# A change to a kernel

A Trainium2 kernel in raw Bass. Each change is traced through the code before it is run; then its result is given, and at the end why.

## The inputs

The reference program's inputs, by name, type and shape:

~~~text
x: float32 [2, 64, 1024]
ctx_4096: float32 [2, 1024, 1024]
L0_xattn_x1_scale: float32 [1]
L0_xattn_x1_zp: float32 [1]
L0_xattn_x2_scale: float32 [1]
L0_xattn_x2_zp: float32 [1]
L0_attn_in_proj_w: float32 [18560, 1024]
L0_attn_conv_w: float32 [10240, 1, 4]
L0_attn_conv_b: float32 [10240]
L0_attn_dt_bias: float32 [128]
L0_attn_A_log: float32 [128]
L0_attn_D: float32 [128]
L0_attn_norm_w: float32 [8192]
L0_attn_out_proj_w: float32 [1024, 8192]
L0_ffn_base_W: float32 [1024, 1024]
L0_ffn_router_W: float32 [8, 1024]
L0_ffn_lora_A: float32 [8, 1024, 16]
L0_ffn_lora_B: float32 [8, 16, 1024]
L1_xattn_W_lin1: float32 [128, 512]
L1_xattn_b_lin1: float32 [128]
L1_xattn_W_lin2: float32 [128, 512]
L1_xattn_b_lin2: float32 [128]
L1_xattn_W_conv1: float32 [64, 128]
L1_xattn_W_conv2: float32 [128, 128]
L1_xattn_W_conv3: float32 [64, 256]
L1_attn_weight: float32 [1024, 1024]
L1_attn_mask: int32 [1024, 1024]
L1_ffn_w12: float32 [2048, 1024]
L1_ffn_b12: float32 [2048]
L1_ffn_w3: float32 [1024, 1024]
L1_ffn_b3: float32 [1024]
~~~

## The kernel

This version passes the check below. Parts that the changes do not touch are left out, as marked.

~~~python
from contextlib import ExitStack
import concourse.bass as bass
from concourse import mybir
F32 = mybir.dt.float32
F16 = mybir.dt.float16
BF16 = mybir.dt.bfloat16
I32 = mybir.dt.int32
ALU = mybir.AluOpType
ACT = mybir.ActivationFunctionType
AX = mybir.AxisListType.X
P = 128
B, L, D = 2, 64, 1024
T = B * L
KC = D // P
HALF = 512
# ... lines 16 to 20 left out
NH, HD, NG, NS, CK = 128, 64, 8, 128, 4
DIN = NH * HD
GH = NH // NG
GB = DIN // NG // P
NBLK = DIN // P
NE, RANK = 8, 16
ER = NE * RANK
N = 1024
C = 64
NM = 4
WIN = 10
NHEAD = 4
CH = C // NHEAD
NT = N // P
BITS = 10
def fcopy(ap, dims, offset=0):
    return bass.AP(tensor=ap.tensor, offset=ap.offset + offset, ap=[list(ap.ap[0])] + [list(d) for d in dims])
class Kit:
    def __init__(self, nc, ctx):
        self.nc, self.ctx = nc, ctx
    def sb(self, name, shape, dt, ctx=None):
# ... lines 42 to 54 stand in the diff
    v.wait_ge(n.stat, n.stats(2))
    nc.vector.bn_aggr(k.mv[:, :], k.bn[:, :, :]).then_inc(n.stat, 1)
    v.wait_ge(n.std, n.stds)
    nc.vector.reciprocal(k.rstd[:, :], k.std[:, :]).then_inc(n.stat, 1)
    v.wait_ge(n.stat, n.stats(4))
    for i in range(2):
        cols = slice(i * HALF, (i + 1) * HALF)
# ... lines 62 to 92 left out
        sc = k.sb("scales", [P, 4], F32, ctx)
# ... lines 94 to 100 left out
        s_x, s_sc, s_co = k.sem("q_x_in"), k.sem("q_scales_in"), k.sem("q_coords_in")
        s_ctx = [k.sem(f"q_ctx_in{i}") for i in range(BUFS)]
        s_const, s_const0 = k.sem("q_const"), k.sem("q_const0")
# ... lines 104 to 106 left out
        s_ct = k.sem("q_coords_turned")
# ... lines 108 to 237 left out
    def __init__(self, nc, v, k, w, s_key, s_ext, s_allmax):
        self.nc, self.v, self.k, self.w = nc, v, k, w
        self.s_key, self.s_ext, self.s_allmax = s_key, s_ext, s_allmax
        self.done = 0
        self.flat = lambda kind, i: w.q[:, kind, i].rearrange("p v b t -> p (v b t)")
        self.xyz = k.coord[:, :].rearrange("p (b c t) -> p (b c) t", b=B, c=3)
# ... lines 244 to 248 left out
        vec, w = self.nc.vector, self.w
# ... lines 250 to 252 left out
        vec, w, link = self.nc.vector, self.w, self.link
# ... lines 254 to 272 left out
        vec, link = self.nc.vector, self.link
        X = [self.flat(1, i) for i in range(3)]
# ... lines 275 to 287 left out
        vec, w, link = self.nc.vector, self.w, self.link
        X = [self.flat(1, i) for i in range(3)]
# ... lines 290 to 292 left out
        link(vec.scalar_tensor_tensor(out=t1, in0=X[2], scalar=1, in1=X[2], op0=SHR, op1=XOR))
# ... lines 294 to 305 left out
        link(vec.scalar_tensor_tensor(out=key, in0=axis(0), scalar=2, in1=axis(2), op0=SHL, op1=OR))
        link(vec.scalar_tensor_tensor(out=key, in0=axis(1), scalar=1, in1=key, op0=SHL, op1=OR))
        top_bit = 1 << (3 * BITS - 1)
        link(vec.tensor_scalar(w.spread[:, 0:NM * B * NT], w.key[:, :], top_bit, 1, AND, SHL))
        link(vec.scalar_tensor_tensor(out=self.k.keys[:, :].bitcast(I32), in0=w.key[:, :], scalar=top_bit,
                                      in1=w.spread[:, 0:NM * B * NT], op0=XOR, op1=OR))
# ... lines 312 to 315 left out
def stage_mixer(nc, k, dr):
    TP = L + CK - 1
    NPAR = CK + 3
    G0 = 5
    with ExitStack() as ctx:
        sb = lambda name, shape, dt=F32: k.sb(name, shape, dt, ctx)
        xpad = sb("xpad", [P, GB, B, TP])
# ... lines 323 to 329 stand in the diff
        BT, CT = sb("BT", [P, NG, T]), sb("CT", [P, NG, T])
        gm = sb("gm", [P, NG, L])
        par, parg = sb("par", [P, NG, GB * NPAR]), sb("parg", [P, GB, NPAR])
# ... lines 333 to 336 left out
        tri_le, tri_gt, tri_s = sb("tri_le", [P, L]), sb("tri_gt", [P, T]), sb("tri_s", [P, P])
        ones = sb("ones_col", [P, 1])
# ... lines 339 to 349 left out
        w.rows = sb("w_rows", [P, NM * B * NT])
        sem = lambda name: k.sem(f"m_{name}")
        s_par, s_const, s_const0 = sem("params_in"), sem("const"), sem("const0")
# ... lines 353 to 360 left out
        s_rhs, s_seg, s_dec, s_M = sem("seg_rhs"), sem("seg"), sem("decay"), sem("M")
        s_xT, s_xs, s_Y, s_z = sem("x_turned"), sem("xs"), sem("Y"), sem("z")
        s_pg, s_y, s_ysq, s_yn = sem("parg"), sem("y"), sem("ysq"), sem("yn")
# ... lines 364 to 366 left out
        keyd = nc.dram_tensor("keys_scratch", [NM * B, N], F32).ap()
        ps = k.ps
# ... lines 369 to 412 left out
        def _(pe):
# ... lines 414 to 455 left out
            def group(g, first):
# ... lines 457 to 476 left out
                if first:
# ... lines 478 to 494 stand in the diff
            out_projection(NG - 1)
            hold_clock(nc, k, 0, 2 * HOLD)
        @block.scalar
        def _(act):
# ... lines 499 to 502 left out
            act.wait_ge(s_proj, 1)
# ... lines 504 to 510 stand in the diff
                                         ps[:, bank, :].rearrange("p (j t) -> p j t", t=T)[:, :, b * L:(b + 1) * L])
                ins.then_inc(s_evac, 1)
            def silu(dst, half, c):
                act.wait_ge(s_cv, 16 * c)
                nc.scalar.activation(dst, xc[:, 4 * half:4 * half + 4, :], ACT.Silu).then_inc(s_silu, 1)
# ... lines 516 to 526 left out
                nc.scalar.activation(gstd[:, :], ps[:, 4, 0:1], ACT.Sqrt, bias=k.eps[:, 0:1], scale=1.0 / (GB * P)).then_inc(s_std, 1)
# ... lines 528 to 534 stand in the diff
                if not first:
# ... lines 536 to 566 left out
        def _(v):
# ... lines 568 to 640 left out
            def after_out(g, first=False):
# ... lines 642 to 647 left out
                for c in range(2):
                    cols = slice(c * HALF, (c + 1) * HALF)
                    vec.scalar_tensor_tensor(out=k.x[:, cols], in0=ps[:, 6 + c, :], scalar=grs[:, 0:1], in1=k.x[:, cols],
                                             op0=ALU.mult, op1=ALU.add).then_inc(s_xup, 1)
            def group(g, first):
# ... lines 653 to 656 left out
                for h in range(2):
                    v.wait_ge(s_evac, 4 * g + G0 + h + 1)
                    v.wait_ge(s_silu, 2 * g + 3 + h)
# ... lines 660 to 676 stand in the diff
                    v.wait_ge(s_xT, 2 * g + h + 1)
                    vec.tensor_tensor(xs[:, h * HALF:(h + 1) * HALF].rearrange("p (a d) -> p a d", d=HD),
                                      ps[:, 2 + h, :].rearrange("p (a d) -> p a d", d=HD),
                                      fcopy(dt_tok[:, bass.ds(g * GH + 8 * h, 8)], [[1, 8], [0, HD]]), ALU.mult).then_inc(s_xs, 1)
# ... lines 681 to 684 left out
# ... lines 685 to 692 stand in the diff
# ... lines 693 to 700 left out
        def _(pool):
            gp = nc.gpsimd
            gp.memset(tri_le[:, :], 1.0).then_inc(s_const0, 1)
            gp.memset(tri_gt[:, :], 0.0).then_inc(s_const0, 1)
# ... lines 705 to 725 stand in the diff
                else:
                    pool.wait_ge(s_seg, g)
                gp.tensor_tensor(seg_rhs[:, :, :], fcopy(adt_tok[:, bass.ds(g * GH, GH)], [[1, GH], [0, L]]),
                                 fcopy(tri_le[:, :], [[0, GH], [1, L]]), ALU.mult).then_inc(s_rhs, 1)
            def load_keys(g, first):
# ... lines 731 to 733 left out
                row = keyd[bass.ds(g, 1), :]
# ... lines 735 to 755 left out
            row = P // 4
            for q in range(4):
                pool.dma_start(bass.AP(tensor=keyd.tensor, offset=keyd.offset + q * row, ap=[[P, row], [row * P, 2], [1, row]]),
# ... lines 759 to 764 stand in the diff
# ... lines 765 to 770 left out
        sb = lambda name, shape, dt=F32: k.sb(name, shape, dt, ctx)
        prob, nmax, esum, ersum = sb("prob", [P, NE]), sb("nmax", [P, 1]), sb("esum", [P, 1]), sb("ersum", [P, 1])
        gt, eq, before = sb("gt", [P, NE, NE]), sb("eq", [P, NE, NE]), sb("before", [P, NE, NE])
        place, wsel = sb("place", [P, NE]), sb("wsel", [P, NE])
        mid, midT = sb("mid", [P, ER]), sb("midT", [P, T])
        sem = lambda name: k.sem(f"e_{name}")
        s_c, s_lr, s_base, s_exp, s_r = sem("const"), sem("logits"), sem("base"), sem("exp"), sem("route")
        s_mt, s_mc, s_out, s_x = sem("mid_turned"), sem("mid_copied"), sem("out"), sem("x")
        n = Norm(k, 2)
        ps = k.ps
# ... lines 781 to 852 left out
def stage_sparse_linear_and_ffn(nc, k, dr, out):
    MB = D // P
    with ExitStack() as ctx:
        sb = lambda name, shape, dt=F32: k.sb(name, shape, dt, ctx)
# ... lines 857 to 859 left out
        sem = lambda name: k.sem(f"f_{name}")
        s_w12 = [sem(f"w12_in{i}") for i in range(4)]
        s_b, s_c = sem("bias_in"), sem("const")
        s_sp, s_x, s_up, s_gate, s_x4, s_out, s_fin, s_store = (sem(i) for i in ("sparse", "x", "up", "gate", "x4", "out", "fin", "stored"))
        n5, n6 = Norm(k, 4), Norm(k, 5)
        ps = k.ps
# ... lines 866 to 927 left out
        def _(v):
# ... lines 929 to 944 left out
            for c in range(2):
                cols = slice(c * HALF, (c + 1) * HALF)
                v.wait_ge(s_out, c + 1)
                nc.vector.tensor_tensor(k.x[:, cols], ps[:, 6 + c, :], k.x[:, cols], ALU.add).then_inc(s_fin, 1)
STEP, TRIO = 24, 3
STEPS = -(-N // STEP)
LEAD = WIN // 2
ROWS = TRIO * WIN
COLS = STEP * WIN
LASTN = N - LEAD - (STEPS - 1) * STEP + LEAD
# ... lines 955 to 960 stand in the diff
FIRST = 2 * PHASES
# ... lines 962 to 972 stand in the diff
        self.fsg = sb("sorted_rows", [P, NT, 2 * P])
        self.W = N + WIN - 1 - LEAD
# ... lines 975 to 986 stand in the diff
        self.OT = [sb(f"OT{u}", [P, 2, B, COLS]) for u in range(2)]
        self.step_sems = [k.sem(f"c_{i}") for i in ("X", "scores", "max", "shifted", "exp", "den", "P", "P_high", "P_low", "P_turned",
                                                    "X_turned", "X_rows", "PV", "O", "H", "reduced")]
# ... lines 990 to 1018 stand in the diff
        def placed(it, ph):
            before = (layer - 1) * (STEPS - STEPS // 2 if ph % 2 == 0 else STEPS // 2)
# ... lines 1021 to 1035 stand in the diff
                body(it, lambda lag, it=it: (it - lag, (it - lag) % PHASES))
# ... lines 1037 to 1041 left out
        inside = lambda it: not isinstance(it, int) or 0 <= it < STEPS
# ... lines 1043 to 1048 stand in the diff
            sp.dma_start(c.blin[:, :], dr[f"b_lin{layer}"]).then_inc(s_w, 16)
            if layer == 1:
# ... lines 1051 to 1057 stand in the diff
            def place(it, ph):
# ... lines 1059 to 1067 left out
        def _(pe):
# ... lines 1069 to 1071 left out
            else:
                for i in range(2):
# ... lines 1074 to 1098 stand in the diff
                    i = b * NM + m
                    if i >= 2:
                        pe.wait_ge(s_row, row0 + i - 1)
                    for t in range(NT):
                        pe.wait_ge(s_perm, perm0 + i * NT + t + 1)
                        for pt in range(NT):
                            for s in range(2):
                                mm = nc.tensor.matmul(ps[:, i % 2, pt * C:(pt + 1) * C], c.perm[:, t % PERMS, pt * P:(pt + 1) * P],
# ... lines 1107 to 1112 stand in the diff
                        g = (b * 2 + a) * 2 + half
                        if g >= 2:
                            pe.wait_ge(s_sc, sc0 + g - 1)
                        for j in range(4):
                            mm = nc.tensor.transpose(ps[:, 2 + half, j * P:(j + 1) * P], c.fsg[:, 4 * half + j, a * P:(a + 1) * P], k.ident[:, :])
                        mm.then_inc(s_st, 1)
# ... lines 1119 to 1125 stand in the diff
                u = ph % 2
# ... lines 1127 to 1129 left out
                X = c.X[u]
# ... lines 1131 to 1152 left out
            def weighted_rows(it, ph):
# ... lines 1154 to 1159 left out
                XR, PT = c.XR[ph], c.PT[ph % 2]
# ... lines 1161 to 1168 left out
            def linear(it, ph):
# ... lines 1170 to 1175 left out
                centre = c.fcl[:, :] if last else c.f16[:, bass.ds(it * STEP + LEAD, STEP)]
                centre = fcopy(centre, [[1, STEP], [0, WIN]])
# ... lines 1178 to 1184 stand in the diff
                            mm = nc.tensor.matmul(ps[half, 7, 0:COLS], c.WN[:, a, b, half], OT[:, a, b, :], start=False, stop=a == 1)
# ... lines 1186 to 1192 stand in the diff
                                              stop=a == 1, skip_group_check=True)
# ... lines 1194 to 1202 left out
            if layer == 2:
                pe.wait_ge(c.conv3_in, 16 * (1 + B))
                pe.wait_ge(s_sub, t0 + STEPS)
                for half in range(2):
                    cols = slice(half * HALF, (half + 1) * HALF)
# ... lines 1208 to 1213 left out
        def _(act):
# ... lines 1215 to 1230 stand in the diff
                    act.wait_ge(s_ord, ord0 + NT * (i + 1))
                    if b and m == 0:
# ... lines 1233 to 1238 stand in the diff
                        act.wait_ge(s_st, st0 + g + 1)
                        sc.copy(c.fsT[:, a * B + b, half * HALF:(half + 1) * HALF], ps[:, 2 + half, :]).then_inc(s_sc, 1)
# ... lines 1241 to 1275 left out
        def _(v):
            vec = nc.vector
            if layer == 1:
                norm_vector(nc, v, k, n)
# ... lines 1280 to 1291 stand in the diff
                    vec.tensor_copy(c.WN[:, :, b, at:at + O], ps[:, 6, 0:2 * O].rearrange("p (a o) -> p a o", a=2)).then_inc(s_wc, 1)
                vec.tensor_copy(c.cb[:, :], ps[:, 6, 3 * P:3 * P + 1]).then_inc(s_wc, 1)
# ... lines 1294 to 1332 stand in the diff
                v.wait_ge(s_H, t0 + it + 1)
                last = isinstance(it, int) and it == STEPS - 1
                cols = LASTN * WIN if last else COLS
# ... lines 1336 to 1375 left out
            def step(it, lagged):
                reduce(*lagged(REDUCE_LAG))
# ... lines 1378 to 1383 stand in the diff
                vec.bn_aggr(c.mvb[:, b, :], c.stats[:, b, :, :].rearrange("p s w -> p (s w)")).then_inc(s_end, 1)
            v.wait_ge(s_end, nb)
            vec.tensor_scalar(c.shift[:, 0:nb], c.mvb[:, 0:nb, 0], c.cb[:, 0:1], c.cb[:, 0:1], ALU.add, ALU.subtract).then_inc(s_end, 1)
# ... lines 1387 to 1395 left out
            v.wait_ge(s_end, 3 * nb + 2)
# ... lines 1397 to 1457 stand in the diff
                if not inside(it):
# ... lines 1459 to 1487 left out
            def low_part(it, ph):
                if not inside(it):
                    return
                PP = c.PP[ph % 2]
# ... lines 1492 to 1496 left out
                low_part(*lagged(0))
# ... lines 1498 to 1503 stand in the diff
        res = c.fsg[:, 0:NT // 2, :].rearrange("p t d -> p (t d)")
        stats, mv, std, rs = sb("o_stats", [P, 2, 6]), sb("o_mv", [P, 2]), sb("o_std", [P, 1]), sb("o_rs", [P, 1])
        sem = lambda name: k.sem(f"o_{name}")
        s_h, s_st, s_std, s_x = (sem(i) for i in ("h", "stat", "std", "x"))
        ps = k.ps
        block = ctx.enter_context(nc.Block())
        @block.tensor
        def _(pe):
            for half in range(2):
                cols = slice(half * HALF, (half + 1) * HALF)
# ... lines 1514 to 1558 left out
    conv = np.concatenate([a["L0_attn_conv_w"][:, 0, :], a["L0_attn_conv_b"][:, None]], axis=1)
# ... lines 1560 to 1575 left out
    for layer, perm in ((1, (2, 0, 3, 1)), (2, (1, 3, 0, 2))):
# ... lines 1577 to 1586 left out
def build(nc, dr, out):
    with ExitStack() as ctx:
# ... lines 1589 to 1591 left out
        k.hT = k.sb("hT", [P, KC, T], F32)
        k.ident = k.sb("ident", [P, P], F32)
# ... lines 1594 to 1603 left out
        k.rank = k.sb("rank", [P, NM * B * NT], F32)
        k.msum = k.sb("msum", [P, KC * 32], F32)
        k.ring_in = [k.sem(f"ring_in{i}") for i in range(6)]
        k.norm_stat, k.norm_std, k.norm_turned, k.norm_copied = (k.sem(f"norm_{i}") for i in ("stat", "std", "turned", "copied"))
# ... lines 1608 to 1613 stand in the diff
            stage_mixer(nc, k, dr)
            stage_lora_experts(nc, k)
        k.wt = k.sb("wt", [P, KC, D], F32)
        k.w3 = k.sb("w3", [P, D // P, D], F32)
        k.wt_in, k.w3_in = k.sem("wt_in"), k.sem("w3_in")
        stage_point_cloud(nc, k, dr)
        stage_sparse_linear_and_ffn(nc, k, dr, out)
def kernel(**inputs):
# ... lines 1622 to 1626 left out
    dr = {n: nc.dram_tensor(f"in_{n}", a.shape, mybir.dt.from_np(a.dtype), kind="ExternalInput").ap() for n, a in arrays.items()}
# ... lines 1628 to 1631 left out
~~~

## The check

Each version is built for the chip and then run in the instruction-level simulator with its race detector on. The run must end, and the outputs must be finite and agree with the reference within bounds. A version can fail by a data race, a semaphore race, a deadlock, NaN or inf, wrong values, a read of memory that it has not written, or a refusal by the build. The simulator fills memory that was never written with NaN and refuses most reads of bytes that still belong to an earlier tile.

## Change 1, to the kernel above

~~~diff
--- before.py
+++ after.py
@@ -42,13 +42,14 @@
         return (ctx or self.ctx).enter_context(self.nc.sbuf_tensor(name, shape, dt))
     def sem(self, name):
         return self.ctx.enter_context(self.nc.semaphore(name))
+SPLIT_NORM = 3
 class Norm:
     def __init__(self, k, nth):
         self.stat, self.std, self.turned, self.copied = k.norm_stat, k.norm_std, k.norm_turned, k.norm_copied
         self.stats = lambda count: 6 * nth + count
         self.stds = nth + 1
         self.turns = lambda count: 2 * nth - 2 + count
-        self.copies = 2 * nth
+        self.copies = 2 * nth if nth < SPLIT_NORM else 2 * nth - 2
 def norm_statistics(nc, k, n, half):
     nc.vector.bn_stats(k.bn[:, half, :], k.x[:, half * HALF:(half + 1) * HALF]).then_inc(n.stat, 1)
 def norm_vector(nc, v, k, n):
@@ -323,7 +324,7 @@
         xc = sb("xc", [P, GB, T])
         xsil, sgate = sb("xsil", [P, GB, T]), sb("sgate", [P, GB, T])
         decay = sb("decay", [P, GH, L])
-        MT = sb("MT", [P, GH, T])
+        MT = sb("MT", [P, GH, L])
         seg_rhs = sb("seg_rhs", [P, GH, L])
         xs = sb("xs", [P, GH * HD])
         z, y, ysq, yn = (sb(f"y_{i}", [P, GB, T]) for i in "zysn")
@@ -478,17 +479,19 @@
                     pe.wait_ge(s_gm, 1)
                 else:
                     out_projection(g - 1)
-                pe.wait_ge(s_M, 2 * g + 2)
+                pe.wait_ge(s_M, g + 1)
                 pe.wait_ge(s_xs, 2 * g + 2)
                 if not first:
                     pe.wait_ge(s_z, 8 * g)
                     pe.wait_ge(s_std, g)
+                nc.tensor.matmul(ps[0:HD, 4, 0:1], xs[:, 0:HD], ones[:, :], start=True, stop=True)
                 for h in range(GH):
-                    j = h // 2
-                    mm = nc.tensor.matmul(ps[h % 2 * HD:(h % 2 + 1) * HD, 4 + j // 4, j % 4 * T:(j % 4 + 1) * T],
-                                          xs[:, h * HD:(h + 1) * HD], MT[:, h, :], start=True, stop=True)
+                    for b in range(B):
+                        rows = slice(b * L, (b + 1) * L)
+                        mm = nc.tensor.matmul(ps[h % 2 * HD:(h % 2 + 1) * HD, 4 + b, h // 2 * L:(h // 2 + 1) * L],
+                                              xs[rows, h * HD:(h + 1) * HD], MT[rows, h, :], start=True, stop=True)
                 mm.then_inc(s_Y, 1)
-            pe.wait_ge(s_const, 10)
+            pe.wait_ge(s_const, 9)
             group(0, True)
             with pe.Fori(1, NG) as g:
                 group(g, False)
@@ -504,7 +507,7 @@
             nc.scalar.activation(dtr[:, :], ps[:, 0, 0:T], ACT.Identity, bias=hp[:, 0:1]).then_inc(s_evac, 1)
             act.wait_ge(s_dt, 1)
             nc.scalar.activation(dte[:, :], dta[:, :], ACT.Exp, scale=-1.0).then_inc(s_dte, 1)
-            act.wait_ge(s_const, 10)
+            act.wait_ge(s_const, 9)
             def pad(bank, half):
                 for b in range(B):
                     ins = nc.scalar.copy(xpad[:, 4 * half:4 * half + 4, b, CK - 1:TP],
@@ -528,7 +531,7 @@
             def decays(g, first):
                 act.wait_ge(s_seg, g + 1)
                 if not first:
-                    act.wait_ge(s_M, 2 * g)
+                    act.wait_ge(s_M, g)
                 nc.scalar.activation(decay[:, :, :].rearrange("p h l -> p (h l)"),
                                      ps[:, 2:4, :].rearrange("p a c -> p (a c)"), ACT.Exp).then_inc(s_dec, 1)
             def group(g, first):
@@ -660,17 +663,14 @@
                     convolve(h, lambda i, c: parg[:, 4 * h + i, c:c + 1], 2 * g + 4 + h)
                 if first:
                     v.wait_ge(s_gp, 1)
-                    v.wait_ge(s_const, 10)
+                    v.wait_ge(s_const, 9)
                     vec.tensor_tensor(gm[:, :, :], ps[:, 4, :].rearrange("p (g l) -> p g l", g=NG), fcopy(tri_le[:, :], [[0, NG], [1, L]]),
                                       ALU.mult).then_inc(s_gm, 1)
                     v.wait_ge(s_gm, 1)
                 v.wait_ge(s_dec, g + 1)
                 if not first:
                     v.wait_ge(s_Y, g)
-                for b in range(B):
-                    tok = slice(b * L, (b + 1) * L)
-                    vec.tensor_tensor(MT[tok, :, b * L:(b + 1) * L], decay[tok, :, :],
-                                      fcopy(gm[tok, bass.ds(g, 1), :], [[0, GH], [1, L]]), ALU.mult).then_inc(s_M, 1)
+                vec.tensor_tensor(MT[:, :, :], decay[:, :, :], fcopy(gm[:, bass.ds(g, 1), :], [[0, GH], [1, L]]), ALU.mult).then_inc(s_M, 1)
                 if first:
                     keys.transform(range(BITS - 4, BITS - 6, -1))
                 for h in range(2):
@@ -685,8 +685,9 @@
                 if not first:
                     v.wait_ge(s_y, 2 * g)
                 for j in range(GB):
-                    vec.scalar_tensor_tensor(out=z[:, j, :], in0=xsil[:, j, :], scalar=parg[:, j, CK + 1:CK + 2],
-                                             in1=ps[:, 4 + j // 4, j % 4 * T:(j % 4 + 1) * T], op0=ALU.mult, op1=ALU.add).then_inc(s_z, 1)
+                    by_batch = lambda x: x[:, j, :].rearrange("p (b l) -> p b l", b=B)
+                    vec.scalar_tensor_tensor(out=by_batch(z), in0=by_batch(xsil), scalar=parg[:, j, CK + 1:CK + 2],
+                                             in1=ps[:, 4:6, j * L:(j + 1) * L], op0=ALU.mult, op1=ALU.add).then_inc(s_z, 1)
             group(0, True)
             keys.transform(range(BITS - 6, 0, -1))
             keys.finish()
@@ -705,21 +706,20 @@
             gp.memset(tri_s[:, :], 1.0).then_inc(s_const0, 1)
             gp.memset(ones[:, :], 1.0).then_inc(s_const, 1)
             gp.memset(xpad[:, :, :, :], 0.0).then_inc(s_const, 1)
-            gp.memset(MT[:, :, :], 0.0).then_inc(s_const, 1)
             pool.wait_ge(s_const0, 3)
             gp.affine_select(out=tri_s[:, :], in_=tri_s[:, :], compare_op=ALU.is_gt, fill=0.0, base=0,
                              pattern=[[-1, P]], channel_multiplier=1).then_inc(s_const, 1)
-            pool.wait_ge(s_const, 4)
+            pool.wait_ge(s_const, 3)
             for b in range(B):
                 rows, cols = slice(b * L, (b + 1) * L), slice(b * L, (b + 1) * L)
                 gp.affine_select(out=tri_le[rows, :], in_=tri_le[rows, :], compare_op=ALU.is_ge, fill=0.0, base=0,
                                  pattern=[[1, L]], channel_multiplier=-1).then_inc(s_const, 1)
+                pool.wait_ge(s_const, 4 + 3 * b)
+                gp.memset(tri_gt[rows, cols], 1.0).then_inc(s_const, 1)
                 pool.wait_ge(s_const, 5 + 3 * b)
-                gp.memset(tri_gt[rows, cols], 1.0).then_inc(s_const, 1)
-                pool.wait_ge(s_const, 6 + 3 * b)
                 gp.affine_select(out=tri_gt[rows, cols], in_=tri_gt[rows, cols], compare_op=ALU.is_gt, fill=0.0, base=0,
                                  pattern=[[-1, L]], channel_multiplier=1).then_inc(s_const, 1)
-                pool.wait_ge(s_const, 7 + 3 * b)
+                pool.wait_ge(s_const, 6 + 3 * b)
             def scaled_steps(g, first):
                 if first:
                     pool.wait_ge(s_dtc, 2)
@@ -759,6 +759,7 @@
                                w.rows[q * row:(q + 1) * row, :].rearrange("c (a p) -> c a p", a=2)).then_inc(s_kd, 16)
             pool.wait_ge(s_kd, 64)
             load_keys(0, True)
+            cloud_constants(nc, pool, k, k.cloud)
             with pool.Fori(1, NG - 1) as g:
                 scaled_steps(g + 1, False)
                 gated(g, False)
@@ -955,6 +956,7 @@
 REG = LASTN - LEAD
 SLOTS = 2 * B * 2
 FAR = -2.0 ** 100
+CENTRES_AFTER = (2, 3, 4, 5)
 S_BANK = (0, 5)
 PERMS = 4
 PHASES = 4
@@ -962,11 +964,56 @@
 LAST = 3
 TURN_LAG, PV_LAG, LINEAR_LAG, REDUCE_LAG = 2, 4, 5, 6
 SCALE = 256.0
-PARTS_AND_WEIGHTS = 2 + B + 1 + 5 + B
+PARTS_AND_WEIGHTS = 3 + B + 1 + 5 + B
+class CloudConstants:
+    def __init__(self, k):
+        self.iota = k.sb("iota", [P, N], F16)
+        self.X = [k.sb(f"X{u}", [P, 4, STEP // TRIO * 32], F16) for u in range(2)]
+        self.PP = [k.sb(f"PP{u}", [P, 2 * SLOTS, 32, 2], F16) for u in range(2)]
+        self.rows_u, self.cols_v = k.sb("mask_rows", [P, P], BF16), k.sb("mask_cols", [P, SLOTS, ROWS], BF16)
+        self.sel = k.sb("repeats", [P, 4, P], F16)
+        self.conv_d, self.blocks = k.sb("conv3_diagonal", [P, 2, P], F32), k.sb("blocks", [P, P], F32)
+        self.fcl = k.sb("f16_last", [P, STEP], F16)
+        self.WC = [k.sb("WC1", [P, 3, 1, P], BF16), k.sb("WC2", [P, 3, B, P], BF16)]
+        self.filled, self.shaped = k.sem("c_filled"), k.sem("c_shaped")
+def cloud_constants(nc, pool, k, c):
+    gp = nc.gpsimd
+    for whole in (c.X[0], c.X[1], c.PP[0], c.PP[1], c.conv_d, c.blocks, c.fcl, c.WC[0], c.WC[1]):
+        gp.memset(whole[(slice(None),) * len(whole.shape)], 0.0).then_inc(c.filled, 1)
+    gp.memset(c.rows_u[:, :], 1.0).then_inc(c.filled, 1)
+    gp.memset(c.cols_v[:, :, :], -FAR).then_inc(c.filled, 1)
+    gp.iota(c.iota[:, :], [[1, N]], base=0, channel_multiplier=0, allow_small_or_imprecise_dtypes=True).then_inc(c.filled, 1)
+    for a in range(2):
+        for b in range(B):
+            at = b * C + a * 2 * CH
+            gp.tensor_copy(c.sel[:, a * B + b, :].rearrange("p (r m c) -> p r m c", r=2, m=NM), fcopy(k.ident[:, at:], [[CH, 2], [0, NM], [1, CH]])).then_inc(c.filled, 1)
+    pool.wait_ge(c.filled, 16)
+    for q in range(4):
+        gp.memset(c.blocks[32 * q:32 * q + 32, 32 * q:32 * q + 32], 1.0).then_inc(c.filled, 1)
+    pool.wait_ge(c.filled, 20)
+    made = 0
+    for r in range(2):
+        half = slice(r * C, (r + 1) * C)
+        for m, cnt, value in ((c.rows_u[half, :].rearrange("p (s i) -> p s i", i=32), 4, 1.0), (c.cols_v[half, :, :], SLOTS, FAR)):
+            gp.affine_select(out=m, in_=m, compare_op=ALU.is_ge, fill=0.0, base=0, pattern=[[0, cnt], [1, m.shape[2]]],
+                             channel_multiplier=-WIN).then_inc(c.shaped, 1)
+            pool.wait_ge(c.shaped, made + 1)
+            gp.affine_select(out=m, in_=m, compare_op=ALU.is_ge, fill=0.0, base=WIN - 1, pattern=[[0, cnt], [-1, m.shape[2]]],
+                             channel_multiplier=WIN).then_inc(c.shaped, 1)
+            pool.wait_ge(c.shaped, made + 2)
+            gp.affine_select(out=m, in_=m, compare_op=ALU.is_ge, fill=value, base=30, pattern=[[0, cnt], [0, m.shape[2]]],
+                             channel_multiplier=-1).then_inc(c.shaped, 1)
+            pool.wait_ge(c.shaped, made + 3)
+            gp.affine_select(out=m, in_=m, compare_op=ALU.is_ge, fill=0.0, base=31, pattern=[[0, cnt], [0, m.shape[2]]],
+                             channel_multiplier=-1).then_inc(c.shaped, 1)
+            made += 4
+    pool.wait_ge(c.shaped, made)
 class Cloud:
     def __init__(self, k, ctx):
         sb = lambda name, shape, dt=F32: k.sb(name, shape, dt, ctx)
-        self.iota = sb("iota", [P, N], F16)
+        made = k.cloud
+        self.iota, self.X, self.PP, self.rows_u, self.cols_v, self.sel = made.iota, made.X, made.PP, made.rows_u, made.cols_v, made.sel
+        self.conv_d, self.blocks, self.fcl, self.WC = made.conv_d, made.blocks, made.fcl, made.WC
         self.perm = sb("perm", [P, PERMS, N], F16)
         self.spl = sb("split", [P, 2, NT, P], F16)
         self.f16 = sb("f16", [P, N], F16)
@@ -975,12 +1022,9 @@
         self.fsT = sb("sortedT", [P, 4, self.W])
         self.pre = sb("first_windows", [P, 4, LEAD, WIN])
         self.fTr = sb("centreT", [P, 4, N])
-        self.fcl = sb("f16_last", [P, STEP], F16)
-        self.X = [sb(f"X{u}", [P, 4, STEP // TRIO * 32], F16) for u in range(2)]
         self.S = [sb(f"S{u}", [P, 2 * SLOTS, ROWS]) for u in range(2)]
         self.mx = [sb(f"mx{u}", [P, 2 * SLOTS]) for u in range(2)]
         self.den = [sb(f"den{u}", [P, 2 * SLOTS]) for u in range(2)]
-        self.PP = [sb(f"PP{u}", [P, 2 * SLOTS, 32, 2], F16) for u in range(2)]
         self.PT = [sb(f"PT{u}", [P, 4, 2 * SLOTS, 32, 2], F16) for u in range(2)]
         self.PC = [sb(f"P_turned{u}", [P, 2 * SLOTS, 32, 2], F16) for u in range(2)]
         self.XR = [self.perm[:, u, :].rearrange("p (s d) -> p s d", s=SLOTS) for u in range(PHASES)]
@@ -990,29 +1034,25 @@
         self.placed = [k.sem(f"c_P_placed{u}") for u in range(2)]
         self.order_sems = [k.sem(f"c_{i}") for i in ("split", "f16", "weight_products", "parts_and_weights", "centre_turned", "centre_copied", "perm",
                                                      "ordered", "rows", "sorted_turned", "sorted_copied", "windows")]
-        self.rows_u, self.cols_v = sb("mask_rows", [P, P], BF16), sb("mask_cols", [P, SLOTS, ROWS], BF16)
         self.stats = sb("stats", [P, B, STEPS, 6])
         self.mvb, self.stdb, self.rsb, self.shift, self.cb = sb("mvb", [P, B, 2]), sb("stdb", [P, B]), sb("rsb", [P, B]), sb("shift", [P, B]), sb("cb", [P, 1])
         self.f1, self.f2 = sb("f1", [P, N]), sb("f2", [P, B, N])
         self.lin_n, self.lin_c = sb("lin_n", [P, 2, P]), sb("lin_c", [P, NM, P])
-        self.sel = sb("repeats", [P, 4, P], F16)
         self.conv, self.blin = sb("conv_t", [P, P]), sb("b_lin", [P, 1])
-        self.conv_d, self.conv_2 = sb("conv3_diagonal", [P, 2, P]), sb("conv3_last", [P, C])
-        self.blocks, self.flag = sb("blocks", [P, P]), sb("block_flags", [P, KC * 32])
+        self.conv_2, self.flag = sb("conv3_last", [P, C]), sb("block_flags", [P, KC * 32])
         self.conv3_in = k.sem("conv3_in")
         self.WN = sb("WN", [P, 2, B, P])
-        self.WC = sb("WC", [P, 3, B, P], BF16)
         self.wparts, self.wrest = sb("WC_parts", [P, 3, P], BF16), sb("WC_rest", [P, P])
 def stage_cloud_layer(nc, k, dr, c, layer):
     O = C * layer
     nb = 1 if layer == 1 else B
     with ExitStack() as ctx:
         sem = lambda name: k.sem(f"c{layer}_{name}")
-        s_w, s_c, s_sel, s_c0 = sem("weights_in"), sem("const"), sem("repeats"), sem("const0")
-        s_turn, s_hT = (k.norm_turned, k.norm_copied) if layer == 1 else (sem("turned"), sem("hT"))
+        s_w, s_zero = sem("weights_in"), sem("placed_zeros")
+        s_turn = k.norm_turned if layer == 1 else sem("turned")
         s_spl, s_f16, s_wp, s_wc, s_ct, s_cc, s_perm, s_ord, s_row, s_st, s_sc, s_fs = c.order_sems
         spl0, f160, wp0, wc0, ct0, cc0, perm0, ord0, row0, st0, sc0, fs0 = ((layer - 1) * i for i in (
-            2, 1, 1, PARTS_AND_WEIGHTS, 8, 8, B * NM * NT, B * NM * NT, B * NM, 8, 8, 2 * LEAD))
+            3, 3, 1, PARTS_AND_WEIGHTS, 8, 8, B * NM * NT, B * NM * NT, B * NM, 8, 8, 2 * LEAD))
         (s_X, s_S, s_max, s_sub, s_E, s_den, s_P, s_hi, s_lo, s_turned, s_xt, s_XR, s_PV, s_O, s_H, s_red) = c.step_sems
         t0 = STEPS * (layer - 1)
         s_PT = c.placed
@@ -1021,15 +1061,16 @@
             return it * 32 + (64 * (before + 1) - 32 * (ph % 2))
         s_end, s_std = sem("end"), sem("std")
         if layer == 1:
-            s_blk, s_sum, s_flag = sem("blocks"), sem("block_sums"), sem("flags")
+            s_sum = sem("block_sums")
         else:
             s_early = sem("early_products")
         n = Norm(k, 3) if layer == 1 else None
-        turns, hT_done = (n.turns, n.copies) if n else (lambda count: count, 2)
+        turns = n.turns if n else lambda count: count
+        WC = c.WC[layer - 1]
         src = k.h if layer == 1 else c.f1
         ps = k.ps
         xt = ps[:, 2, :].bitcast(F16)
-        parts = c.fsg[:, :, :].rearrange("p t d -> p (t d)").bitcast(F16).rearrange("p (s n) -> p s n", n=N)
+        parts = [c.PC[u][:, :, :, :].rearrange("p s i w -> p (s i w)") for u in range(2)]
         block = ctx.enter_context(nc.Block())
         def walk(eng, body):
             for it in range(FIRST):
@@ -1043,6 +1084,9 @@
         after = lambda it, lag: not isinstance(it, int) or it >= lag
         @block.sync
         def _(sp):
+            if layer == 1:
+                for u in range(2):
+                    sp.dma_start(c.PT[u][:, :, :, :, :].rearrange("p q s i w -> p q (s i w)"), fcopy(c.X[u][:, 0, :], [[0, 4], [1, N]])).then_inc(s_zero, 16)
             sp.dma_start(c.lin_n[:, :, :], dr[f"lin_n{layer}"]).then_inc(s_w, 16)
             sp.dma_start(c.lin_c[:, :, :], dr[f"lin_c{layer}"]).then_inc(s_w, 16)
             sp.dma_start(c.conv[:, :], dr[f"conv_t{layer}"]).then_inc(s_w, 16)
@@ -1051,7 +1095,6 @@
                 sp.dma_start(k.wt[:, :, :], dr["wt"]).then_inc(k.wt_in, 16)
                 sp.dma_start(k.w3[:, :, :], dr["w3"]).then_inc(k.w3_in, 16)
                 sp.dma_start(c.conv_2[:, :], dr["conv3_last"]).then_inc(c.conv3_in, 16)
-                sp.wait_ge(s_blk, 2)
                 for b in range(B):
                     rows = slice(b * C, (b + 1) * C)
                     sp.dma_start(c.conv_d[rows, :, rows], dr["conv3_diag"]).then_inc(c.conv3_in, 16)
@@ -1074,25 +1117,24 @@
                     for j in range(4):
                         mm = nc.tensor.transpose(ps[:, i, j * P:(j + 1) * P], src[:, (4 * i + j) * P:(4 * i + j + 1) * P], k.ident[:, :])
                     mm.then_inc(s_turn, 1)
-            pe.wait_ge(s_w, 64)
-            for a in range(2):
-                nc.tensor.matmul(ps[:, 6, a * O:(a + 1) * O], c.lin_n[:, a, :], c.conv[:, 0:O], start=True, stop=True)
-            for m in range(NM):
-                nc.tensor.matmul(ps[:, 6, 2 * O:3 * O], c.lin_c[:, m, :], c.conv[:, 0:O], start=m == 0, stop=m == NM - 1)
-            nc.tensor.matmul(ps[:, 6, 3 * P:3 * P + 1], c.conv[:, :], c.blin[:, :], start=True, stop=True).then_inc(s_wp, 1)
-            pe.wait_ge(s_wc, wc0 + 1)
-            if layer == 1:
-                pe.wait_ge(s_sel, 4)
-            for g in range(8):
-                ab, half = g // 2, g % 2
-                if g >= 2:
-                    pe.wait_ge(s_cc, cc0 + g - 1)
-                for s in range(2):
-                    mm = nc.tensor.matmul(ps[:, 4 + g % 2, :], c.sel[:, ab, :], parts[:, s, half * HALF:(half + 1) * HALF], start=s == 0, stop=s == 1)
-                mm.then_inc(s_ct, 1)
-            if layer == 1:
-                pe.wait_ge(s_blk, 6)
-                nc.tensor.matmul(ps[:, 7, 0:KC * 32], c.blocks[:, :], k.msum[:, :], start=True, stop=True).then_inc(s_sum, 1)
+            def weight_products():
+                pe.wait_ge(s_w, 64)
+                for a in range(2):
+                    nc.tensor.matmul(ps[:, 6, a * O:(a + 1) * O], c.lin_n[:, a, :], c.conv[:, 0:O], start=True, stop=True)
+                for m in range(NM):
+                    nc.tensor.matmul(ps[:, 6, 2 * O:3 * O], c.lin_c[:, m, :], c.conv[:, 0:O], start=m == 0, stop=m == NM - 1)
+                nc.tensor.matmul(ps[:, 6, 3 * P:3 * P + 1], c.conv[:, :], c.blin[:, :], start=True, stop=True).then_inc(s_wp, 1)
+                if layer == 1:
+                    nc.tensor.matmul(ps[:, 7, 0:KC * 32], c.blocks[:, :], k.msum[:, :], start=True, stop=True).then_inc(s_sum, 1)
+            def centres(ab):
+                pe.wait_ge(s_wc, wc0 + 3)
+                for half in range(2):
+                    g = 2 * ab + half
+                    if g >= 2:
+                        pe.wait_ge(s_cc, cc0 + g - 1)
+                    for s in range(2):
+                        mm = nc.tensor.matmul(ps[:, 4 + half, :], c.sel[:, ab, :], parts[s][:, half * HALF:(half + 1) * HALF], start=s == 0, stop=s == 1)
+                    mm.then_inc(s_ct, 1)
             pe.wait_ge(s_wc, wc0 + 2)
             for b in range(B):
                 for m in range(NM):
@@ -1107,6 +1149,10 @@
                                                       c.spl[:, s, t, b * C:(b + 1) * C], start=t + pt + s == 0,
                                                       stop=t == NT - 1 and pt == NT - 1 and s == 1)
                         mm.then_inc(s_ord, 1)
+                    if i == 0:
+                        weight_products()
+                    if i in CENTRES_AFTER:
+                        centres(CENTRES_AFTER.index(i))
                 pe.wait_ge(s_row, row0 + NM * (b + 1))
                 for a in range(2):
                     for half in range(2):
@@ -1119,7 +1165,7 @@
             pe.wait_ge(s_cc, cc0 + 8)
             pe.wait_ge(s_sc, sc0 + 8)
             pe.wait_ge(s_wc, wc0 + PARTS_AND_WEIGHTS)
-            pe.wait_ge(s_f16, f160 + 1)
+            pe.wait_ge(s_f16, f160 + 3)
             def scores(it, ph):
                 if not inside(it):
                     return
@@ -1178,7 +1224,7 @@
                 OT = c.OT[ph % 2]
                 if layer == 1:
                     for s in range(3):
-                        nc.tensor.matmul(ps[:, 7, 0:COLS], c.WC[:, s, 0, :], centre, start=s == 0, stop=False)
+                        nc.tensor.matmul(ps[:, 7, 0:COLS], WC[:, s, 0, :], centre, start=s == 0, stop=False)
                     for a in range(2):
                         for b in range(B):
                             half = slice(b * C, (b + 1) * C)
@@ -1186,7 +1232,7 @@
                 else:
                     for b in range(B):
                         for s in range(3):
-                            nc.tensor.matmul(ps[:, 7, b * COLS:(b + 1) * COLS], c.WC[:, s, b, :], centre, start=b + s == 0, stop=False,
+                            nc.tensor.matmul(ps[:, 7, b * COLS:(b + 1) * COLS], WC[:, s, b, :], centre, start=b + s == 0, stop=False,
                                              skip_group_check=True)
                     for a in range(2):
                         mm = nc.tensor.matmul(ps[:, 7, 0:B * COLS], c.WN[:, a, 0, :], OT[:, a, :, :].rearrange("p b n -> p (b n)"), start=False,
@@ -1215,16 +1261,19 @@
             sc = nc.scalar
             if layer == 1:
                 norm_scalar(nc, act, k, n)
+            for half in range(2):
+                act.wait_ge(s_turn, turns(half + 1))
+                sc.mul(c.spl[:, 0, 4 * half:4 * half + 4, :], ps[:, half, :].rearrange("p (c t) -> p c t", t=P), SCALE).then_inc(s_spl, 1)
             if n:
                 act.wait_ge(n.stat, n.stats(6))
-            sc.mul(parts[:, 0, :], src[:, :], SCALE).then_inc(s_spl, 1)
-            act.wait_ge(s_turn, turns(1))
-            sc.copy(k.hT[:, 0:4, :], ps[:, 0, :].rearrange("p (c t) -> p c t", t=P)).then_inc(s_hT, 1)
-            act.wait_ge(s_hT, hT_done)
-            sc.mul(c.spl[:, 0], k.hT[:, :, :], SCALE).then_inc(s_spl, 1)
-            for g in range(8):
-                act.wait_ge(s_ct, ct0 + g + 1)
-                sc.mul(c.fTr[:, g // 2, g % 2 * HALF:(g % 2 + 1) * HALF], ps[:, 4 + g % 2, :], 1 / SCALE).then_inc(s_cc, 1)
+            sc.mul(parts[0], src[:, :], SCALE).then_inc(s_spl, 1)
+            sc.copy(c.f16[:, :], src[:, :]).then_inc(s_f16, 1)
+            sc.copy(c.fcl[:, 0:REG], src[:, N - REG:N]).then_inc(s_f16, 1)
+            sc.copy(c.fcl[:, REG:LASTN], src[:, 0:LEAD]).then_inc(s_f16, 1)
+            def centres(ab):
+                for half in range(2):
+                    act.wait_ge(s_ct, ct0 + 2 * ab + half + 1)
+                    sc.mul(c.fTr[:, ab, half * HALF:(half + 1) * HALF], ps[:, 4 + half, :], 1 / SCALE).then_inc(s_cc, 1)
             for b in range(B):
                 for m in range(NM):
                     i = b * NM + m
@@ -1233,6 +1282,8 @@
                         act.wait_ge(s_st, st0 + 4)
                     sc.mul(fcopy(c.fsg[:, :, m * CH:], [[2 * P, NT], [C, NHEAD], [1, CH]]),
                            ps[:, i % 2, :].rearrange("p (t h c) -> p t h c", t=NT, h=NHEAD), 1 / SCALE).then_inc(s_row, 1)
+                    if i in CENTRES_AFTER:
+                        centres(CENTRES_AFTER.index(i))
                 for a in range(2):
                     for half in range(2):
                         g = (b * 2 + a) * 2 + half
@@ -1280,12 +1331,7 @@
             def second_part(at, whole, first, made):
                 v.wait_ge(s_spl, spl0 + made)
                 vec.scalar_tensor_tensor(out=at, in0=whole, scalar=SCALE, in1=first, op0=ALU.mult, op1=ALU.subtract).then_inc(s_wc, 1)
-            v.wait_ge(s_turn, turns(2))
-            vec.tensor_copy(k.hT[:, 4:8, :], ps[:, 1, :].rearrange("p (c t) -> p c t", t=P)).then_inc(s_hT, 1)
-            second_part(parts[:, 1, :], src[:, :], parts[:, 0, :], 1)
-            second_part(c.spl[:, 1], k.hT[:, :, :], c.spl[:, 0], 2)
             def weights():
-                v.wait_ge(s_c, 1)
                 v.wait_ge(s_wp, wp0 + 1)
                 for b in range(B):
                     at = b * C if layer == 1 else 0
@@ -1294,39 +1340,43 @@
                 rest = ps[:, 6, 2 * O:3 * O]
                 for s in range(3):
                     if s:
-                        v.wait_ge(s_wc, wc0 + 2 + B + 2 * s)
+                        v.wait_ge(s_wc, wc0 + 3 + B + 2 * s)
                         vec.tensor_tensor(c.wrest[:, 0:O], rest, c.wparts[:, s - 1, 0:O], ALU.subtract).then_inc(s_wc, 1)
                         rest = c.wrest[:, 0:O]
-                        v.wait_ge(s_wc, wc0 + 3 + B + 2 * s)
+                        v.wait_ge(s_wc, wc0 + 4 + B + 2 * s)
                     vec.tensor_copy(c.wparts[:, s, 0:O], rest).then_inc(s_wc, 1)
-                v.wait_ge(s_wc, wc0 + 2 + B + 1 + 5)
+                v.wait_ge(s_wc, wc0 + 3 + B + 1 + 5)
                 for b in range(B):
                     rows = slice(b * C, (b + 1) * C)
-                    dst = c.WC[rows, :, 0, b * C:(b + 1) * C] if layer == 1 else c.WC[rows, :, b, :]
+                    dst = WC[rows, :, 0, b * C:(b + 1) * C] if layer == 1 else WC[rows, :, b, :]
                     vec.tensor_copy(dst, c.wparts[rows, :, 0:O]).then_inc(s_wc, 1)
-            v.wait_ge(s_c, 2)
-            for b in range(B):
-                for m in range(NM):
-                    i = b * NM + m
-                    for t in range(NT):
-                        if i * NT + t >= PERMS:
-                            v.wait_ge(s_ord, ord0 + i * NT + t + 1 - PERMS)
-                        at = (m * B + b) * NT + t
-                        vec.tensor_scalar(c.perm[:, t % PERMS, :], c.iota[:, :], k.rank[:, at:at + 1], None, ALU.is_equal).then_inc(s_perm, 1)
-                        if i * NT + t == PERMS - 1:
-                            weights()
-                    if layer == 1 and i == 0:
-                        v.wait_ge(s_sum, 1)
-                        vec.tensor_scalar(c.flag[:, :], ps[:, 7, 0:KC * 32], 0.0, None, ALU.is_gt).then_inc(s_flag, 1)
-            v.wait_ge(s_sc, sc0 + 8)
-            row = c.W
-            ends = lambda at, dims: fcopy(c.fsT[:, 0, at:], [[row, 4]] + dims)
-            vec.tensor_copy(c.fsT[:, :, N:row], ends(N - 1, [[0, row - N]])).then_inc(s_fs, 1)
-            for i in range(LEAD):
-                vec.tensor_copy(c.pre[:, :, i, 0:i + LEAD + 1], c.fsT[:, :, 0:i + LEAD + 1]).then_inc(s_fs, 1)
-                if i < LEAD - 1:
-                    vec.tensor_copy(c.pre[:, :, i, i + LEAD + 1:WIN], ends(i + LEAD, [[0, WIN - i - LEAD - 1]])).then_inc(s_fs, 1)
-            v.wait_ge(s_c, 5)
+            for i in range(NM * B):
+                b, m = i // NM, i % NM
+                for t in range(NT):
+                    if i * NT + t >= PERMS:
+                        v.wait_ge(s_ord, ord0 + i * NT + t + 1 - PERMS)
+                    at = (m * B + b) * NT + t
+                    vec.tensor_scalar(c.perm[:, t % PERMS, :], c.iota[:, :], k.rank[:, at:at + 1], None, ALU.is_equal).then_inc(s_perm, 1)
+                    if i * NT + t == 2 * layer - 1:
+                        for half in range(2):
+                            second_part(c.spl[:, 1, 4 * half:4 * half + 4, :], ps[:, half, :].rearrange("p (c t) -> p c t", t=P),
+                                        c.spl[:, 0, 4 * half:4 * half + 4, :], half + 1)
+                if i == 0:
+                    second_part(parts[1], src[:, :], parts[0], 3)
+                if i == 1:
+                    weights()
+                if layer == 1 and i == 2:
+                    v.wait_ge(s_sum, 1)
+                    vec.tensor_scalar(c.flag[:, :], ps[:, 7, 0:KC * 32], 0.0, None, ALU.is_gt)
+            def edges():
+                v.wait_ge(s_sc, sc0 + 8)
+                row = c.W
+                ends = lambda at, dims: fcopy(c.fsT[:, 0, at:], [[row, 4]] + dims)
+                vec.tensor_copy(c.fsT[:, :, N:row], ends(N - 1, [[0, row - N]])).then_inc(s_fs, 1)
+                for i in range(LEAD):
+                    vec.tensor_copy(c.pre[:, :, i, 0:i + LEAD + 1], c.fsT[:, :, 0:i + LEAD + 1]).then_inc(s_fs, 1)
+                    if i < LEAD - 1:
+                        vec.tensor_copy(c.pre[:, :, i, i + LEAD + 1:WIN], ends(i + LEAD, [[0, WIN - i - LEAD - 1]])).then_inc(s_fs, 1)
             def reduce(it, ph):
                 if not inside(it):
                     return
@@ -1378,6 +1428,8 @@
                 shift(*lagged(0))
                 turn(*lagged(TURN_LAG))
                 denominators(*lagged(0))
+                if isinstance(it, int) and it == TURN_LAG:
+                    edges()
             walk(v, step)
             v.wait_ge(s_red, t0 + STEPS)
             for b in range(nb):
@@ -1397,61 +1449,8 @@
         @block.gpsimd
         def _(pool):
             gp = nc.gpsimd
-            gp.memset(c.WN[:, :, :, :], 0.0)
-            gp.memset(c.WC[:, :, :, :], 0.0).then_inc(s_c, 1)
             if layer == 1:
-                gp.iota(c.iota[:, :], [[1, N]], base=0, channel_multiplier=0, allow_small_or_imprecise_dtypes=True).then_inc(s_c, 1)
-                for a in range(2):
-                    for b in range(B):
-                        at = b * C + a * 2 * CH
-                        gp.tensor_copy(c.sel[:, a * B + b, :].rearrange("p (r m c) -> p r m c", r=2, m=NM),
-                                       fcopy(k.ident[:, at:], [[CH, 2], [0, NM], [1, CH]])).then_inc(s_sel, 1)
-                gp.memset(c.conv_d[:, :, :], 0.0).then_inc(s_blk, 1)
-                gp.memset(c.blocks[:, :], 0.0).then_inc(s_blk, 1)
-                pool.wait_ge(s_blk, 2)
-                for q in range(4):
-                    gp.memset(c.blocks[32 * q:32 * q + 32, 32 * q:32 * q + 32], 1.0).then_inc(s_blk, 1)
-                pool.wait_ge(s_blk, 6)
-                for u in range(2):
-                    gp.memset(c.X[u][:, :, :], 0.0).then_inc(s_c0, 1)
-                    gp.memset(c.PP[u][:, :, :, :], 0.0).then_inc(s_c0, 1)
-                    gp.memset(c.PT[u][:, :, :, :, :], 0.0).then_inc(s_c0, 1)
-                gp.memset(c.rows_u[:, :], 1.0).then_inc(s_c0, 1)
-                gp.memset(c.cols_v[:, :, :], -FAR).then_inc(s_c0, 1)
-                pool.wait_ge(s_c0, 8)
-                for r in range(2):
-                    half = slice(r * C, (r + 1) * C)
-                    for i, (m, cnt, value) in enumerate(((c.rows_u[half, :].rearrange("p (s i) -> p s i", i=32), 4, 1.0), (c.cols_v[half, :, :], SLOTS, FAR))):
-                        made = 8 + 8 * r + 4 * i
-                        gp.affine_select(out=m, in_=m, compare_op=ALU.is_ge, fill=0.0, base=0, pattern=[[0, cnt], [1, m.shape[2]]],
-                                         channel_multiplier=-WIN).then_inc(s_c0, 1)
-                        pool.wait_ge(s_c0, made + 1)
-                        gp.affine_select(out=m, in_=m, compare_op=ALU.is_ge, fill=0.0, base=WIN - 1, pattern=[[0, cnt], [-1, m.shape[2]]],
-                                         channel_multiplier=WIN).then_inc(s_c0, 1)
-                        pool.wait_ge(s_c0, made + 2)
-                        gp.affine_select(out=m, in_=m, compare_op=ALU.is_ge, fill=value, base=30, pattern=[[0, cnt], [0, m.shape[2]]],
-                                         channel_multiplier=-1).then_inc(s_c0, 1)
-                        pool.wait_ge(s_c0, made + 3)
-                        gp.affine_select(out=m, in_=m, compare_op=ALU.is_ge, fill=0.0, base=31, pattern=[[0, cnt], [0, m.shape[2]]],
-                                         channel_multiplier=-1).then_inc(s_c0, 1)
-                pool.wait_ge(s_c0, 24)
-                gp.memset(c.fcl[:, :], 0.0).then_inc(s_c, 1)
-                pool.wait_ge(n.stat, n.stats(6))
-            else:
-                gp.memset(c.fcl[:, :], 0.0).then_inc(s_c, 1)
-                gp.memset(c.X[0][:, :, :], 0.0).then_inc(s_c, 1)
-            pool.wait_ge(s_c, 3)
-            gp.tensor_copy(c.f16[:, :], src[:, :]).then_inc(s_f16, 1)
-            pool.wait_ge(s_f16, f160 + 1)
-            gp.tensor_copy(c.fcl[:, 0:REG], c.f16[:, N - REG:N]).then_inc(s_c, 1)
-            gp.tensor_copy(c.fcl[:, REG:LASTN], c.f16[:, 0:LEAD]).then_inc(s_c, 1)
-            if layer == 1:
-                pool.wait_ge(k.wt_in, 16)
-                pool.wait_ge(s_flag, 1)
-                w = k.wt[:, :, :].rearrange("p k (n j) -> p (k n) j", j=32)
-                gp.tensor_tensor(w, w, fcopy(c.flag[:, :], [[1, KC * 32], [0, 32]]), ALU.mult)
-            else:
-                pool.wait_ge(s_c, 5)
+                pool.wait_ge(s_zero, 32)
             pool.wait_ge(s_cc, cc0 + 8)
             pool.wait_ge(s_sc, sc0 + 7)
             def differences(it, ph):
@@ -1498,6 +1497,10 @@
             differences(0, 0)
             differences(1, 1)
             walk(pool, step)
+            if layer == 2:
+                pool.wait_ge(k.wt_in, 16)
+                w = k.wt[:, :, :].rearrange("p k (n j) -> p (k n) j", j=32)
+                gp.tensor_tensor(w, w, fcopy(c.flag[:, :], [[1, KC * 32], [0, 32]]), ALU.mult)
 def stage_cloud_output(nc, k, dr, c):
     with ExitStack() as ctx:
         sb = lambda name, shape, dt=F32: k.sb(name, shape, dt, ctx)
@@ -1608,6 +1611,7 @@
         k.moe_in = k.sem("moe_in")
         k.coord_ready = k.sem("coord_ready")
         k.ps = ctx.enter_context(nc.psum_tensor("ps", [P, 8, HALF], F32))
+        k.cloud = CloudConstants(k)
         with ExitStack() as early:
             k.ring = k.sb("ring", [P, 24, D], F32, early)
             stage_quantised_product(nc, k, dr)
~~~

### Trace

1. Inventory, in diff order.
 - `Norm.copies` drops by 2 from nth 3.
 - Mixer: `MT` becomes [P,16,64]. Y is two K=64 matmuls per head into banks 4+b. A `ones` matmul is added. `s_M` rises once per group. `s_const` totals 9. z reads `ps[:, 4:6, ...]`.
 - Pool in the mixer calls `cloud_constants` (`c.filled`, `c.shaped`).
 - `CloudConstants` lives for the whole kernel; `WC` is split per layer.
 - Cloud: `PT` is zeroed by DMA (`s_zero`), `parts` moves from `fsg` to `PC`, and the split reads PSUM directly.
 - Cloud: `weight_products` and `centres` are interleaved with sorting, f16/fcl copies go to ScalarE, `edges` enters the walk, and the `wt` masking moves to layer 2.

2. Norm count. Layer 1 no longer increments `norm_copied`; before, it did so twice (`s_hT`). Norm 2 ends at 4, so norm 4 should wait for 6 and norm 5 for 8. `2 * nth - 2` gives 6 and 8. `turns` is unchanged, as the transposes still increment `s_turn`.

3. `s_const`. ones 1, xpad 2, tri_s 3; `wait_ge(s_const, 3)`. For b=0: tri_le 4 (wait 4), memset 5 (wait 5), affine 6 (wait 6). For b=1: 7, 8, 9 with waits 7, 8, 9. The three consumers wait for 9. The removed MT memset needs a replacement writer: `vec.tensor_tensor(MT[:, :, :], ...)` writes all of MT before PE passes `s_M`.

4. `s_M`. VectorE raises it to g+1 in group g. PE waits for g+1; ScalarE waits for g before overwriting `decay`, so group g-1's product is finished. At g=7 these are 8 and 7. MT reuse is guarded by `s_Y >= g`.

5. Y values. Head h, batch b lands at partitions h%2*64, bank 4+b, columns h//2*64; the last is 448:512, one bank exactly. z for j reads `ps[:, 4:6, j*64:(j+1)*64]`, giving [P,2,64], matching `by_batch` of z and xsil. The dropped off-diagonal blocks were zeros. Only one operand is PSUM, so VectorE's limit holds.

6. Do two row tiles meet in one bank? The Trainium skill warns that TensorE writes from different row tiles into one bank collide. Rows 0-63 write only bank 4 and rows 64-127 only bank 5; different column tiles may share a bank. The added matmul is full-height into bank 4, column 0, followed by a 64-row one there. That is a full-height matmul rather than a second row tile of the same mode, and by the skill matmuls start and complete in program order on TensorE. The column is overwritten with start=True. Its inputs are ready: `s_xs` is waited for, and `ones` is under s_const 9. The old bank 4 readers are closed by `s_gm`, `s_z` and `s_std`.

7. `cloud_constants` counts. Nine zero fills, rows_u, cols_v, iota: 12; four sel copies: 16, as waited. Blocks: 20, as waited. `shaped`: four per mask, four masks, 16; each dependent select waits for made+1..+3. The first-mask select follows the fill through wait 20. Everything is closed by the final wait, well before the cloud block.

8. Space. Added bytes per partition: iota 2048, X 4096, PP 4096, masks 736, sel 1024, conv_d 1024, blocks 512, fcl 48, WC 2304; total 15888. MT returns 4096. The mixer coexists with a 98304-byte ring; its full total cannot be formed because several tensors are left out. The cloud stage itself grows by only 768 bytes.

9. Layer PSUM split. ScalarE writes spl half 0 (s_spl 1), half 1 (2), then parts[0] (3) after `n.stat`. VectorE reads bank half only after s_spl half+1, so no two engines read one bank. PE starts sorting into bank 0 after `s_wc >= wc0 + 2`, which follows both reads. In layer 1 VectorE does this after perm t=1, in layer 2 after t=3; neither needs `s_ord` yet.

10. `s_wc` totals. 2 spl, 1 parts, 2 WN, 1 cb: 6. wparts0 7; s=1 waits for 3+2+2=7, wrest 8, waits for 8, 9; s=2 waits for 9, 10, waits for 10, 11; the final wait is 11; two WC copies: 13. The constant is 3+2+1+5+2=13.

11. Interleaving. After i=0 PE does `weight_products`; VectorE finishes the i=1 perms, then waits for `s_wp`. After i=2 PE runs `centres(0)` with s_wc 3 already due from the end of VectorE's i=0. ScalarE handles row 2, then those centres. PE's i=3 needs s_row 2; `centres(1)` needs s_cc 1, produced after row 2. At the batch boundary PE waits for s_row 4; ScalarE is past row 3 and its centre copies need s_ct 3 and 4, already issued. i=4 and i=5 repeat it, ending at s_cc 8. No cycle appears.

12. `parts` in PC: 16*32*2=1024 elements, equal to N. PC is refilled only by `turn`, which depends on scores issued after all centres.

13. PT zeroing. The source `X[u][:, 0, :]` extended to 1024 elements is exactly X's row, repeated by a zero step. Pool waits for `s_zero` 32, both DMAs, before `differences` writes X; P placement follows from X, so PT writes are ordered too.

14. Removed memsets. WN: layer 1 writes precisely the `WN[:, a, b, half]` blocks read; layer 2 writes all. fcl 16:24 stays zero and 0:16 is rewritten. For X[0] in layer 2, is stale data harmful? Step 0 places 24 windows; the padding was zeroed once. The last step's placement is left out. In layer 2 the old memset also supplied the third `s_c` count, taken by iota in layer 1.

15. `edges` at it=2. If step 0 needed `pre`, this would deadlock. The centres begin at it*24+5, and fcl puts points 0:5 in step 42, so `pre` belongs to the last step; step 41's windows end at 1016, short of N. `s_fs` makes 1+5+4=10=2*LEAD. The wait on it is left out.

16. `flag` has no increment, but is read in layer 2's Pool code, in a later block after that VectorE stream. `wt_in` is still waited for. c.blocks and conv_d are filled before the cloud block, so dropping the `s_blk` waits leaves no unwritten read.

17. Weighing: no printed line shows a fault. The riskiest new access is the row-tiled Y product, closed by `4 + b` keeping each row tile in its own bank. The residue is mixer space and the unseen `s_fs` wait. A pass is forecast.

Verdict before the run: it passes the check (chance of passing: 80 in 100).

### Result

The version passed the check. It also gave the right result on a Trainium2 chip.

## Why change 1 passed

A near version failed with a data race:

~~~text
RaceCondition: Serialization hazard (Pool instruction with Q7 core 2 writing SBUF partitions 32-47 then Pool instruction with Q7 core 0 writing SBUF partitions 32-47): the earlier instruction is Pool instruction #60 and engine Pool is only synchronized with Pool instructions through #55 when the current instruction issues; two Q7 cores both reading, or both writing, the same 16 SBUF partitions at the same time can corrupt data and hang the Pool engine (seen on trn2 hardware). Make the Pool engine wait for the earlier instruction's completion before it issues the current one.
Earlier instruction:
[cut]
~~~

From that version to this one:

~~~diff
--- before.py
+++ after.py
@@ -983,12 +983,13 @@
     gp.memset(c.rows_u[:, :], 1.0).then_inc(c.filled, 1)
     gp.memset(c.cols_v[:, :, :], -FAR).then_inc(c.filled, 1)
-    gp.iota(c.iota[:, :], [[1, N]], base=0, channel_multiplier=0, allow_small_or_imprecise_dtypes=True)
+    gp.iota(c.iota[:, :], [[1, N]], base=0, channel_multiplier=0, allow_small_or_imprecise_dtypes=True).then_inc(c.filled, 1)
     for a in range(2):
         for b in range(B):
             at = b * C + a * 2 * CH
-            gp.tensor_copy(c.sel[:, a * B + b, :].rearrange("p (r m c) -> p r m c", r=2, m=NM), fcopy(k.ident[:, at:], [[CH, 2], [0, NM], [1, CH]]))
-    pool.wait_ge(c.filled, 11)
+            gp.tensor_copy(c.sel[:, a * B + b, :].rearrange("p (r m c) -> p r m c", r=2, m=NM), fcopy(k.ident[:, at:], [[CH, 2], [0, NM], [1, CH]])).then_inc(c.filled, 1)
+    pool.wait_ge(c.filled, 16)
     for q in range(4):
-        gp.memset(c.blocks[32 * q:32 * q + 32, 32 * q:32 * q + 32], 1.0)
+        gp.memset(c.blocks[32 * q:32 * q + 32, 32 * q:32 * q + 32], 1.0).then_inc(c.filled, 1)
+    pool.wait_ge(c.filled, 20)
     made = 0
     for r in range(2):
@@ -1007,4 +1008,5 @@
                              channel_multiplier=-1).then_inc(c.shaped, 1)
             made += 4
+    pool.wait_ge(c.shaped, made)
 class Cloud:
     def __init__(self, k, ctx):
~~~

The easiest place to break is the new `cloud_constants` on the Pool queue. There the `c.blocks` memsets start at partitions 0, 32, 64 and 96, and the `affine_select` calls on `c.rows_u` and `c.cols_v` start at 0 and 64. Q7 cores are counted from the operand's start partition, so partitions 32-47 belong to core 2 in an instruction starting at 0 and to core 0 in one starting at 32. The Trainium skill's GPSIMD page says consecutive Pool instructions are no barrier between cores; the message adds that two cores writing the same 16 partitions can corrupt data and hang the engine.

The near version gave `iota`, the four `sel` copies and the four `blocks` memsets no increment and, on `c.filled`, waited only for 11. Its message has core 2, then core 0, writing partitions 32-47, with Pool synchronized through #55 while the earlier instruction is #60. The pair is likely the last `sel` copy and the `blocks` memset at 32: eleven counted instructions, then five uncounted ones, put that copy five later.

This version counts all of them: `pool.wait_ge(c.filled, 16)` before the `blocks` memsets, `pool.wait_ge(c.filled, 20)` before the selects, and `pool.wait_ge(c.shaped, made)` at the end.

The trace in hindsight. The forecast was right. Step 7 decided it: 9+3+4=16, 16+4=20 and 4*4=16 match the waits, though it names neither the Q7 core overlap that makes them necessary nor the uncounted form that fails.

No step that the forecast rests on is false. Step 14 has one slip: in the old layer 1 `iota` made the second `s_c` count and the `c.fcl` memset the third; `X[0]`'s memset made the third in layer 2.

Recounts agree: `s_const` 9, `s_wc` 2+1+2+1+2+3+2=13, norm copies 6 and 8, and 15888 bytes of constants.

Step 8 left the mixer total open; the build settles that it fits. Step 15 left the `s_fs` wait unseen and step 14 the last step's placement of `X`; the pass in the simulator and the right result on the chip show no fault there. Step 6 relied on issue order for the full-height `ones` matmul; the run raised no bank conflict.

To carry over. When Pool set-up code moves or is merged, list each instruction's start partition and check that a completion wait separates any two that put different Q7 cores on the same 16 partitions, counting every instruction that lacks an increment.
